# A change to a kernel

A Trainium2 kernel in raw Bass. Each change is traced through the code before it is run; then its result is given, and at the end why.

## The inputs

From the reference program:

~~~python
kernel_name = 'mk_early_fusion_d1_tok_img1024_r4_aae693'
~~~

The reference program's inputs, by name, type and shape:

~~~text
x: float32 [64, 3, 96, 96]
txt: float32 [64, 77, 256]
L0_tok_W: float32 [256, 768]
L0_tok_b: float32 [256]
L0_tok_cls_token: float32 [1, 1, 256]
L0_tok_pos_enc: float32 [1, 37, 256]
L0_attn_W_in: float32 [256, 1024]
L0_attn_conv_w: float32 [512, 4]
L0_attn_conv_b: float32 [512]
L0_attn_W_x: float32 [512, 48]
L0_attn_W_dt: float32 [16, 512]
L0_attn_b_dt: float32 [512]
L0_attn_A_log: float32 [512, 16]
L0_attn_D: float32 [512]
L0_attn_W_out: float32 [512, 256]
L0_ffn_index_b: int32 [512]
L0_ffn_index_t: int32 [512]
L0_ffn_sw1: float32 [128, 256]
L0_ffn_sb1: float32 [128]
L0_ffn_sw2: float32 [128, 256]
L0_ffn_sb2: float32 [128]
L0_ffn_sw3: float32 [256, 128]
L0_ffn_sb3: float32 [256]
L0_ffn_s_ln_g: float32 [128]
L0_ffn_s_ln_b: float32 [128]
L0_ffn_sg_w: float32 [1, 256]
L0_ffn_sg_b: float32 [1]
L0_ffn_eg_w: float32 [8, 256]
L0_ffn_eg_b: float32 [8]
L0_ffn_exp_bias: float32 [8]
L0_ffn_ew1: float32 [8, 128, 256]
L0_ffn_eb1: float32 [8, 128]
L0_ffn_ew2: float32 [8, 128, 256]
L0_ffn_eb2: float32 [8, 128]
L0_ffn_ew3: float32 [8, 256, 128]
L0_ffn_eb3: float32 [8, 256]
L0_ffn_sel_ln_g: float32 [128]
L0_ffn_sel_ln_b: float32 [128]
~~~

## The kernel

This version passes the check below. Parts that the changes do not touch are left out, as marked.

~~~python
from contextlib import ExitStack
import concourse.bass as bass
from concourse import mybir
ALU = mybir.AluOpType
ACT = mybir.ActivationFunctionType
AX = mybir.AxisListType
F32 = mybir.dt.float32
I32 = mybir.dt.int32
P = 128
EPS = 1e-5
BIG = 1e30
A_TOP = -1e-26
ON_POOL = (1, 4, 6, 9, 11, 13)
def fusion_kernel(nc, x_patches, txt_t, tok_w, tok_b, cls_t, pos_t, w_in, conv_w, conv_b, w_x, w_dt, b_dt,
                  a_log, d_skip, w_out, index_b, index_t, sw1, sb1, sw2, sb2, sw3, sb3, s_ln_g, s_ln_b,
                  gate_w, sg_b, eg_b, exp_bias, ew1, eb1, ew2, eb2, ew3, eb3, sel_ln_g, sel_ln_b, out):
    GROUPS, _, FK, IMG2 = x_patches.shape
    SEQ = 2
    IMG = IMG2 // SEQ
    TXT = txt_t.shape[-1]
    T = 1 + IMG + TXT
    TOK = SEQ * T
    DM = out.shape[2]
    DC = DM // P
    DI = d_skip.shape[0] * d_skip.shape[1]
    CH = DI // P
    NQ = 4
    DQ = P // NQ
# ... lines 29 to 33 left out
    TAPS = conv_w.shape[2]
    PAD = TAPS - 1
    R = w_dt.shape[0]
    H = sw3.shape[0]
    BATCH = GROUPS * SEQ
    ROWS = BATCH * T
    XRING, SLOTS, HRING = 8, 2, 4
    LEAD = 3
    M = index_b.shape[0] * index_b.shape[1]
    MT = M // P
    E = gate_w.shape[2] - 1
# ... lines 45 to 51 left out
    out_groups = out.rearrange("(g s) t d -> g t s d", s=SEQ)
    out_rows = out.rearrange("b t d -> (b t) d")
    with ExitStack() as whole:
        def sem(name):
            return whole.enter_context(nc.semaphore(name))
        def sb_in(stack, name, shape, dt=F32):
            return stack.enter_context(nc.sbuf_tensor(name, shape, dt))
        psum = whole.enter_context(nc.psum_tensor("psum", [P, 8, 512], F32))
# ... lines 60 to 70 left out
        with ExitStack() as ctx:
# ... lines 72 to 94 left out
            ident = sb("ident", [P, P])
# ... lines 96 to 135 left out
            ob = sb("ob", [P, SEQ, DM])
            e1 = sb("e1", [P, DC, E * H])
            e2 = sb("e2", [P, DC, E * H])
            e3 = sb("e3", [P, E, DM])
# ... lines 140 to 144 left out
            selb_e = sb("selb_e", [P, E, E])
# ... lines 146 to 155 left out
            hot = sb("hot", [P, MT, E])
# ... lines 157 to 164 left out
            eb1b = in_conv[:, 0:E * H]
            eb2b = in_conv[:, E * H:2 * E * H]
            eb3r = in_conv[0:E, 2 * E * H:2 * E * H + DM]
            eb3x = in_conv[0:E, 2 * E * H + DM:2 * E * H + 2 * DM]
            in_delta = delta4[:].rearrange("p h j c t -> p (h j c t)")
            a2 = in_delta[:, 0:2 * E * H].rearrange("p (m e h) -> p m e h", m=2, e=E)
# ... lines 171 to 173 left out
            at = in_u[:, 0:2 * E * H].rearrange("p (m e h) -> p m e h", m=2, e=E)
            xm = in_u[:, 2 * E * H:2 * E * H + MT * DM].rearrange("p (m d) -> p m d", m=MT)
            in_ring = xr[:].rearrange("p k j t -> p (k j t)")
            a1 = in_ring[:, 0:MT * E * H].rearrange("p (m e h) -> p m e h", m=MT, e=E)
# ... lines 178 to 180 left out
            xmt = cbc[:].rearrange("p a n t -> p (a n t)")[:, 0:DC * MT * P].rearrange("p (k m t) -> p k m t", k=DC, m=MT)
# ... lines 182 to 185 left out
            YB, AB, BB, CB = 4, 5, 6, 7
# ... lines 187 to 212 left out
            gw_in = sem("gw_in")
            ew_in = sem("ew_in")
            eb_in = sem("eb_in")
            pool_c = sem("pool_c")
# ... lines 217 to 223 left out
            xmt_ev = sem("xmt_ev")
            gate_mm = sem("gate_mm")
            gate_act = sem("gate_act")
            gate_step = sem("gate_step")
            hot_mm = sem("hot_mm")
            hot_ev = sem("hot_ev")
            h12_mm = sem("h12_mm")
            a_done = sem("a_done")
            at_done = sem("at_done")
            shared_done = sem("shared_done")
            gated_1 = sem("gated_1")
# ... lines 235 to 237 left out
            eb3_mm = sem("eb3_mm")
            eb3_done = sem("eb3_done")
# ... lines 240 to 246 left out
            GW = [(gw[:], gate_w), (gb[:, 0:1], sg_b.partition_broadcast(P)), (gb[:, 1:], eg_b.partition_broadcast(P)),
                  (xb[:], exp_bias.partition_broadcast(P)), (selg[:], sel_ln_g), (selb[:], sel_ln_b)]
            GW_IN = 16 * len(GW)
            EW = [(e1[:], ew1), (e2[:], ew2), (e3[:], ew3)]
            EW_IN = 16 * len(EW)
            EB = [(eb1b, eb1.partition_broadcast(P)), (eb2b, eb2.partition_broadcast(P)), (eb3r, eb3)]
            EB_IN = 16 * len(EB)
            GATE_STEPS = 17
# ... lines 255 to 304 left out
            x2t_ev = sem("x2t_ev")
# ... lines 306 to 318 left out
            o_done = sem("o_done")
            out_out = sem("out_out")
# ... lines 321 to 339 left out
            def runs(g):
                return not isinstance(g, int) or 0 <= g < GROUPS
            def over_steps(e, body, first=None, ready=None, last=None):
                turns = (GROUPS - 8) // HRING
                for i in range(-2, 3):
                    if i == -2 and first is not None:
                        first()
                    else:
                        body(i, i % HRING)
                    if i == -1 and ready is not None:
                        ready()
# ... lines 351 to 357 stand in the diff
            def product_done(e, i, k):
                if k in ON_POOL:
                    e.wait_ge(c_pool, N_POOL * i + ON_POOL.index(k) + 1)
                else:
                    e.wait_ge(c_dve, N_DVE * i + ON_DVE.index(k) + 1)
            with nc.Block() as block:
                @block.sync
                def _(sp):
                    def load_patches(g):
                        sp.dma_start(xp[:], x_patches[g]).then_inc(xp_in, 16)
                    def load_text(g, r):
                        for s in range(SEQ):
                            sp.dma_start(h0[:, r, :, s * T + 1 + IMG:(s + 1) * T], txt_t[g, :, :, s]).then_inc(txt_in, 16)
                    def keep_u(half):
                        rows = u_scratch[half].rearrange("j d x -> (j d) x")
                        sp.dma_start(rows, u[:, 2 * half:2 * half + 2].rearrange("p c t -> p (c t)")).then_inc(u_out_s[half], 16)
                    def delta_rows(half):
                        return delta_scratch[half].rearrange("j d (z t) -> (j d) z t", t=T)
                    def keep_delta(half):
                        sp.dma_start(delta_rows(half)[:, :, 1:],
                                     delta[:, 2 * half:2 * half + 2].rearrange("p c (s t) -> p (c s) t", s=SEQ)[:, :, 1:]
                                     ).then_inc(delta_out_s[half], 16)
                    def spread(scratch, dst, half, done):
                        rows = scratch[half].rearrange("j d x -> d j x")
                        for q in range(NQ):
                            sp.dma_start(dst[q * DQ:(q + 1) * DQ, half].rearrange("p j c t -> p j (c t)"),
                                         rows).then_inc(done[half], 16)
                    def spread_half(g, half):
                        need(sp, dbu_done, UNITS * (g - 1) + UNITS // 2 * (half + 1))
                        need(sp, exp_done, UNITS * (g - 1) + UNITS // 2 * (half + 1))
                        sp.wait_ge(u_out_s[half], 16 * (g + 1))
                        spread(u_scratch, u4, half, u_in)
                        sp.wait_ge(delta_out_s[half], 16 * (g + 2))
# ... lines 391 to 396 left out
                    def body(i, r):
                        p = (r + 1) % 2
                        if runs(i + 3):
                            sp.wait_ge(tok_mm, i + 3)
                            load_patches(i + 3)
                        if runs(i + 1):
                            sp.wait_ge(dbl_ev, i + 2)
                            sp.dma_start(bc_scratch[p], dbl[0:2 * NS, :]).then_inc(bc_out, 16)
                            sp.wait_ge(bc_out, 16 * (i + 2))
                            rows_out(bbc, p, 0, b_in)
                            rows_out(cbc, p, NS, c_in)
                            for half in range(2):
                                sp.wait_ge(delta_done, 2 * i + 3 + half)
                                keep_delta(half)
                            for half in range(2):
                                sp.wait_ge(u_done, 2 * i + 3 + half)
                                keep_u(half)
                            spread_half(i + 1, 0)
                        if runs(i + 3):
                            need(sp, h2_mm, i)
                            sp.wait_ge(cent_mm, i + 3)
                            load_text(i + 3, (r + 3) % HRING)
                        if runs(i - 3):
                            sp.wait_ge(o_done, i - 2)
                            sp.dma_start(out_groups[i - 3], ob[0:T]).then_inc(out_out, 16)
                        if runs(i - 1):
                            sp.wait_ge(h2_ev, i)
                            sp.dma_start(h2_groups[i - 1], h2[0:T, p]).then_inc(h2_out, 16)
# ... lines 425 to 427 left out
                    for dst, src in token_loads:
                        sp.dma_start(dst, src).then_inc(token_in, 16)
                    load_text(0, 0)
                    for dst, src in conv_loads:
                        sp.dma_start(dst, src).then_inc(conv_in, 16)
                    for dst, src in const_loads:
                        sp.dma_start(dst, src).then_inc(const_in, 16)
                    sp.dma_start(raw[:, 0], index_b).then_inc(idx_in, 16)
                    sp.dma_start(raw[:, 1], index_t).then_inc(idx_in, 16)
                    sp.wait_ge(const_pool, CONST_POOL)
                    for half in range(2):
                        sp.dma_start(delta_scratch[half].rearrange("j d x -> (j d) x"),
                                     delta[:, 2 * half:2 * half + 2].rearrange("p c t -> p (c t)")).then_inc(delta_out_s[half], 16)
                    def experts():
                        for dst, src in GW:
                            sp.dma_start(dst, src).then_inc(gw_in, 16)
                        for dst, src in EW:
                            sp.dma_start(dst, src).then_inc(ew_in, 16)
                    def expert_biases():
                        sp.wait_ge(conv_mm, 2 * GROUPS)
# ... lines 448 to 453 stand in the diff
                def _(pe):
                    def project(p, bank, at):
                        for c in range(2):
                            for k in range(DC):
                                mm = pe.matmul(bank[:, c], win[:, k, at + c * P:at + (c + 1) * P], xh[:, p, k],
                                               start=(k == 0), stop=(k == DC - 1))
                        return mm
                    def tokens(g):
                        pe.wait_ge(xp_in, 16 * (g + 1))
                        need(pe, xs_done, 2 * g)
                        for c in range(DC):
                            for k in range(FK):
                                mm = pe.matmul(tok_ps[:, c], tokw[:, k, c * P:(c + 1) * P], xp[:, k],
                                               start=(k == 0), stop=(k == FK - 1))
                        mm.then_inc(tok_mm, 1)
                    def center(g, r):
                        pe.wait_ge(img_done, g + 1)
                        pe.wait_ge(txt_in, 16 * SEQ * (g + 1))
                        for c in range(DC):
                            for k in range(DC):
                                mm = pe.matmul(pair(CB)[:, c], (cent_d if c == k else neg_mean)[:], h0[:, r, k],
                                               start=(k == 0), stop=(k == DC - 1))
                        mm.then_inc(cent_mm, 1)
                    def var(g):
                        pe.wait_ge(sq_done, g + 1)
                        for k in range(DC):
                            mm = pe.matmul(var_ps, mean_w[:], sq[:, k], start=(k == 0), stop=(k == DC - 1))
                        mm.then_inc(var_mm, 1)
                    def proj_x(g, p, half):
                        if half == 0:
                            pe.wait_ge(xh_done, g + 1)
                        elif runs(g - 4):
                            pe.wait_ge(x2t_ev, g - 3)
# ... lines 487 to 489 left out
                    def convolve(g, half):
# ... lines 491 to 493 left out
                        for c in range(2):
                            at = 2 * half + c
# ... lines 496 to 498 left out
                            mm = pe.matmul(pair(CB)[:, c], conv_d[:, at, TAPS], ones[:], start=False, stop=True)
                        mm.then_inc(conv_mm, 1)
                    def proj_z(g, p, half):
# ... lines 502 to 507 left out
                        project(p, pair(BB), (CH + 2 * half) * P).then_inc(z_mm, 1)
                    def proj_bcdt(g, p):
# ... lines 510 to 516 left out
                        for c in range(CH):
                            mm = pe.matmul(dbl_ps, wx[:, c], xs[:, p, c], start=(c == 0), stop=(c == CH - 1))
                        mm.then_inc(dbl_mm, 1)
                    def proj_delta(g):
# ... lines 521 to 527 left out
                        for half in range(2):
                            for c in range(2):
                                mm = pe.matmul(dt_bank(half)[:, c], wdt[32:33 + R, (2 * half + c) * P:(2 * half + c + 1) * P],
                                               dbl[32:33 + R, :], start=True, stop=True)
                            mm.then_inc(dt_mm, 1)
                        if isinstance(g, int) and g == 0:
                            fold_means()
                    def reduce_states(i, r, k):
# ... lines 536 to 542 left out
                        for j in range(J):
                            mm = pe.matmul(y_ps[j * DQ:(j + 1) * DQ], fold[:], xr[:, k % XRING, j],
                                           start=False, stop=(n == NI - 1))
                        mm.then_inc(red_mm, 1)
                    def out_proj(g, r):
                        pe.wait_ge(y_done, CH // 2 * (g + 1))
                        if runs(g - 2):
                            pe.wait_ge(o_done, g - 1)
                        else:
                            pe.wait_ge(delta_done, 2 * g + 5)
                        for s in range(SEQ):
# ... lines 554 to 556 left out
                            for c in range(CH):
                                mm = pe.matmul(h2_ps[:, s], y[:, r % 2, c, s * T:(s + 1) * T], wout[:, c],
                                               start=False, stop=(c == CH - 1))
                        mm.then_inc(h2_mm, 1)
                    def h2_turn(g):
                        pe.wait_ge(h2n_done, g + 1)
                        if runs(g + 3):
                            pe.wait_ge(delta_done, 2 * g + 8)
                        elif runs(g + 2):
                            pe.wait_ge(sz_done, 2 * GROUPS)
                        else:
                            pe.wait_ge(x2t_ev, g)
                        for k in range(DC):
                            for s in range(SEQ):
                                mm = pe.transpose(x2t_ps[:, k, s], h2n[0:T, s, k * P:(k + 1) * P], ident[0:T, 0:T])
                        mm.then_inc(x2t_mm, 1)
                    def ffn_in(g):
                        pe.wait_ge(x2t_ev, g + 1)
                        if runs(g + 1):
                            pe.wait_ge(h2_ev, g + 2)
                        else:
                            pe.wait_ge(o_done, g)
                        for s in range(SEQ):
                            for k in range(DC):
                                pe.matmul(f12_ps[:, s], x2t[:, k, s], w12[:, k], start=(k == 0), stop=False)
                            mm = pe.matmul(f12_ps[:, s], ones[0:1, 0:T], b12[0:1], start=False, stop=True)
                        mm.then_inc(f12_mm, 1)
                    def v_turn(g):
                        pe.wait_ge(vs_done, g + 1)
                        if runs(g + 4):
                            pe.wait_ge(delta_done, 2 * g + 9)
                        for s in range(SEQ):
                            mm = pe.transpose(vt_ps[:, s], vv[0:T, s], ident[0:T, 0:T])
                        mm.then_inc(vt_mm, 1)
                    def ffn_out(g, p):
                        if not isinstance(g, int) or g == 0:
                            pe.wait_ge(bias_in, 16 * 2 * SEQ)
                        pe.wait_ge(vt_ev, g + 1)
                        for s in range(SEQ):
                            pe.matmul(f3_ps[:, s], plus[0:T + 1], h2[0:T + 1, p, s], start=True, stop=False)
                            mm = pe.matmul(f3_ps[:, s], vt[:, s], w3[:], start=False, stop=True)
                        mm.then_inc(f3_mm, 1)
                    def body(i, r):
                        p = r % 2
                        for k in range(UNITS):
# ... lines 602 to 619 left out
                            if k == 6 and runs(i - 2):
                                h2_turn(i - 2)
# ... lines 622 to 625 left out
                            if k == 11 and runs(i - 2):
                                ffn_in(i - 2)
# ... lines 628 to 647 left out
                    def fold_means():
                        pe.wait_ge(const_in, CONST_IN)
                        pe.wait_ge(const_dve, CONST_DVE)
                        for o in range(DC):
                            for k in range(DC):
                                pe.matmul(psum[:, 0, o * 2 * H:(o + 1) * 2 * H], (cent_d if o == k else neg_mean)[:], w12[:, k],
                                          start=(k == 0), stop=(k == DC - 1))
# ... lines 655 to 675 stand in the diff
                        for k in range(DC):
# ... lines 677 to 723 stand in the diff
                        c, n, v = k // NI, k % NI, UNITS * i + k
                        if k == 0:
                            act.wait_ge(delta_in[0], 16 * NQ * (i + 1))
                        if k == UNITS // 2:
                            act.wait_ge(delta_in[1], 16 * NQ * (i + 1))
                        back = (k - SLOTS) % UNITS
# ... lines 730 to 734 left out
                        for j in range(J):
                            ins = nc.scalar.activation(slot(k)[:, j * TOK:(j + 1) * TOK], delta4[:, c // 2, j, c % 2], ACT.Exp,
                                                       scale=a_neg[:, c, j, n:n + 1])
                        ins.then_inc(exp_done, 1)
                    def center_out(g, p):
                        act.wait_ge(cent_mm, g + 1)
                        nc.scalar.activation(xh[:, p], pair(CB), ACT.Copy).then_inc(cent_done, 1)
                    def square(g):
                        nc.scalar.activation(sq[:], pair(CB), ACT.Square).then_inc(sq_done, 1)
                    def rstd_out(g):
# ... lines 745 to 747 left out
                        nc.scalar.activation(rstd_ps, lnv[:], ACT.Exp, scale=-0.5).then_inc(rstd_done, 1)
# ... lines 749 to 753 left out
                    def x_gate(g, half):
                        act.wait_ge(conv_mm, 2 * g + 1 + half)
                        need(act, delta_done, 2 * g)
                        nc.scalar.activation(x_tanh[:, 2 * half:2 * half + 2], pair(CB), ACT.Tanh).then_inc(xt_done, 1)
                    def z_gate(g, half):
                        act.wait_ge(z_mm, 2 * g + 1 + half)
                        nc.scalar.activation(z_tanh[:], pair(BB), ACT.Tanh).then_inc(zt_done, 1)
# ... lines 761 to 768 left out
                    def softplus_exp(g):
                        act.wait_ge(abs_done, 2 * g + 2)
                        nc.scalar.activation(soft[:], soft[:], ACT.Exp, scale=-1.0).then_inc(spe_done, 1)
# ... lines 772 to 779 left out
                    def ln2_rstd(g):
# ... lines 781 to 783 left out
                        nc.scalar.activation(rs2[0:T], lv2[0:T], ACT.Exp, scale=-0.5).then_inc(rs2_done, 1)
# ... lines 785 to 790 left out
                    def x2t_copy(g):
                        act.wait_ge(x2t_mm, g + 1)
                        nc.scalar.activation(x2t[:], x2t_ps, ACT.Copy).then_inc(x2t_ev, 1)
                    def ffn_tanh(g):
                        act.wait_ge(f12_mm, g + 1)
                        nc.scalar.activation(gate[0:T], f12_ps[:, :, 0:H], ACT.Tanh, scale=0.5).then_inc(th_done, 1)
                    def ln3_rstd(g):
                        act.wait_ge(mv3_done, g + 1)
                        nc.scalar.activation(lv3[0:T], mv3[0:T, :, 1], ACT.Ln, bias=eps[0:T, 0:1]).then_inc(lv3_done, 1)
                        act.wait_ge(lv3_done, g + 1)
                        nc.scalar.activation(rs3[0:T], lv3[0:T], ACT.Exp, scale=-0.5).then_inc(rs3_done, 1)
                    def v_scale(g):
                        act.wait_ge(rs3_done, g + 1)
                        for s in range(SEQ):
                            ins = nc.scalar.activation(vv[0:T, s], vv[0:T, s], ACT.Copy, scale=rs3[0:T, s:s + 1])
                        ins.then_inc(vs_done, 1)
                    def out_copy(g):
                        act.wait_ge(f3_mm, g + 1)
                        need(act, out_out, 16 * g)
                        nc.scalar.activation(ob[0:T], f3_ps, ACT.Copy).then_inc(o_done, 1)
                    def vt_copy(g):
                        act.wait_ge(vt_mm, g + 1)
                        nc.scalar.activation(vt[:], vt_ps, ACT.Copy).then_inc(vt_ev, 1)
                    def body(i, r):
                        p = r % 2
                        for k in range(UNITS):
# ... lines 817 to 853 left out
                            if k == 13 and runs(i - 2):
                                ffn_tanh(i - 2)
# ... lines 856 to 880 left out
                    over_steps(act, body, first, ready)
                    def expert_rstd(m):
                        act.wait_ge(lnm, 2 * m + 2)
                        nc.scalar.activation(mlv[:, m:m + 1], mmv[:, m, 1:2], ACT.Ln, bias=eps[:, 0:1]).then_inc(mlv_done, 1)
                        act.wait_ge(mlv_done, m + 1)
                        nc.scalar.activation(mrs[:, m:m + 1], mlv[:, m:m + 1], ACT.Exp, scale=-0.5).then_inc(mrs_done, 1)
                    def rows_copy(m):
                        act.wait_ge(xmt_mm, m + 1)
                        nc.scalar.activation(xmt[:, :, m], psum[:, YB + m % 2, 0:DC * P].rearrange("p (k t) -> p k t", k=DC),
                                             ACT.Copy).then_inc(xmt_ev, 1)
                    def affine(m):
                        act.wait_ge(hot_rs, 4 * m + 4)
                        for x in range(E):
                            ins = nc.scalar.activation(a1[:, m, x], a1[:, m, x], ACT.Identity,
                                                       bias=ebs[:, m, x:x + 1], scale=ers[:, m, x:x + 1])
                        ins.then_inc(zn_done, 1)
                    def zt_copy(m):
                        act.wait_ge(zt_mm, m + 1)
                        if m >= 2:
# ... lines 900 to 926 stand in the diff
                        v = UNITS * i + k
                        dve.wait_ge(exp_done, v + 1)
                        dve.wait_ge(dbu_done, v + 1)
                        x = xr[:, k % XRING].rearrange("p j t -> p (j t)")
                        nc.vector.tensor_tensor_scan(x if k in ON_POOL else slot(k), slot(k), x, 0.0,
                                                     ALU.mult, ALU.add).then_inc(scan_done, 1)
# ... lines 933 to 941 left out
                    def y_out(g, p, half):
                        dve.wait_ge(red_mm, UNITS * g + 2 * NI * (half + 1))
                        need(dve, h2_mm, g - 1)
                        nc.vector.tensor_tensor(y[:, p, 2 * half:2 * half + 2], pair(YB), sz[:, p, 2 * half:2 * half + 2],
                                                ALU.mult).then_inc(y_done, 1)
                    def image_tokens(g, r):
                        dve.wait_ge(tok_mm, g + 1)
                        nc.vector.tensor_tensor(
                            h0[:, r].rearrange("p c (s t) -> p c s t", s=SEQ)[:, :, :, 1:1 + IMG],
                            tok_ps.rearrange("p c (s t) -> p c s t", s=SEQ),
                            pos[:, :, 1:].unsqueeze(2).to_broadcast([P, DC, SEQ, IMG]), ALU.add).then_inc(img_done, 1)
# ... lines 953 to 957 left out
                    def x_silu(g, p, half):
                        dve.wait_ge(xt_done, 2 * g + 1 + half)
                        need(dve, red_mm, UNITS * (g - 2) + (2 * half + 1) * NI + 1)
                        nc.vector.scalar_tensor_tensor(out=xs[:, p, 2 * half:2 * half + 2], in0=x_tanh[:, 2 * half:2 * half + 2],
                                                       scalar=1.0, in1=pair(CB), op0=ALU.add, op1=ALU.mult).then_inc(xs_done, 1)
                    def z_silu(g, p, half):
                        dve.wait_ge(zt_done, 2 * g + 1 + half)
                        nc.vector.scalar_tensor_tensor(out=sz[:, p, 2 * half:2 * half + 2], in0=z_tanh[:], scalar=1.0,
                                                       in1=pair(BB), op0=ALU.add, op1=ALU.mult).then_inc(sz_done, 1)
                    def delta_out(g):
                        dve.wait_ge(spl_done, g + 1)
                        for half in range(2):
                            need(dve, u_done, 2 * g)
                            need(dve, delta_in[half], 16 * NQ * g)
                            nc.vector.scalar_tensor_tensor(out=delta[:, 2 * half:2 * half + 2], in0=dt_bank(half), scalar=0.0,
                                                           in1=soft[:, 2 * half:2 * half + 2], op0=ALU.max,
                                                           op1=ALU.add).then_inc(delta_done, 1)
# ... lines 975 to 988 left out
                    def ffn_gate(g):
                        dve.wait_ge(th_done, g + 1)
                        nc.vector.scalar_tensor_tensor(out=gate[0:T], in0=gate[0:T], scalar=1.0, in1=f12_ps[:, :, 0:H],
                                                       op0=ALU.add, op1=ALU.mult).then_inc(gate_done, 1)
                        dve.wait_ge(gate_done, g + 1)
                        need(dve, vt_mm, g)
                        nc.vector.scalar_tensor_tensor(out=vv[0:T], in0=gate[0:T], scalar=0.5, in1=f12_ps[:, :, H:],
                                                       op0=ALU.mult, op1=ALU.mult).then_inc(v_done, 1)
                    def ln3_stats(g):
                        dve.wait_ge(v_done, g + 1)
                        for s in range(SEQ):
                            ins = nc.vector.bn_stats(st3[0:T, s], vv[0:T, s])
                        ins.then_inc(st3_done, 1)
                    def ln3_ready(g):
                        dve.wait_ge(st3_done, g + 1)
                        need(dve, lv3_done, g)
                    def ln3_moments(g):
                        for s in range(SEQ):
                            ins = nc.vector.bn_aggr(mv3[0:T, s], st3[0:T, s])
                        ins.then_inc(mv3_done, 1)
# ... lines 1009 to 1077 left out
                    def first():
# ... lines 1079 to 1086 left out
                        for k in range(DC):
                            const(nc.vector.tensor_tensor(
                                h0[:, :, k].rearrange("p a (s t) -> p a s t", s=SEQ)[:, :, :, 0],
                                cls[:, k:k + 1].unsqueeze(2).to_broadcast([P, HRING, SEQ]),
                                pos[:, k, 0:1].unsqueeze(2).to_broadcast([P, HRING, SEQ]), ALU.add))
# ... lines 1092 to 1106 left out
                        const(nc.vector.tensor_tensor(fold[:], ident[:, 0:DQ], ident[:, DQ:2 * DQ], ALU.add))
                        for q in range(2, NQ):
                            dve.wait_ge(const_dve, done[0])
                            const(nc.vector.tensor_tensor(fold[:], fold[:], ident[:, q * DQ:(q + 1) * DQ], ALU.add))
                        const(nc.vector.tensor_scalar(gw3, w3[:], lng[:, 0:1], None, ALU.mult))
                        const(nc.vector.tensor_copy(lnb_row, lnb[:, 0:1].to_broadcast([P, P])))
                        const(nc.vector.tensor_scalar(cent_h, ident[:], -1.0 / H, None, ALU.add))
                        for c in range(CH):
                            const(nc.vector.tensor_scalar(skip_w[:, c], ident[:], dsk[:, c:c + 1], None, ALU.mult))
# ... lines 1116 to 1119 left out
                        assert done[0] == CONST_DVE
                        for half in range(2):
                            dve.wait_ge(delta_out_s[half], 16)
                    def means_out():
                        dve.wait_ge(const_pe, 1)
                        nc.vector.tensor_copy(w12[:], psum[:, 0, 0:2 * DM].rearrange("p (k h) -> p k h", k=DC)).then_inc(const_ev, 1)
# ... lines 1126 to 1134 stand in the diff
                        dve.wait_ge(lnm, 2 * m + 1)
                        nc.vector.bn_aggr(mmv[:, m], mst[:, m]).then_inc(lnm, 1)
                    def expert_rows(m):
                        dve.wait_ge(mrs_done, m + 1)
                        nc.vector.tensor_scalar(xm[:, m], hg[:, m], mmv[:, m, 0:1], mrs[:, m:m + 1],
                                                ALU.subtract, ALU.mult).then_inc(xm_done, 1)
# ... lines 1141 to 1146 left out
                    def choose(ins):
                        steps[0] += 1
                        ins.then_inc(gate_step, 1)
                        dve.wait_ge(gate_step, steps[0])
                    dve.wait_ge(gate_mm, MT)
                    dve.wait_ge(gw_in, GW_IN)
                    choose(nc.vector.tensor_tensor(sc[:], psum[:, CB, 0:MT * (1 + E)].rearrange("p (m e) -> p m e", m=MT),
                                                 gb[:].unsqueeze(1).to_broadcast([P, MT, 1 + E]), ALU.add))
                    dve.wait_ge(gate_act, 1)
                    choose(nc.vector.tensor_scalar(sc[:], sc[:], 1.0, None, ALU.add))
                    choose(nc.vector.reciprocal(sc[:], sc[:]))
                    choose(nc.vector.tensor_tensor(biased[:], sc[:, :, 1:], xb[:].unsqueeze(1).to_broadcast([P, MT, E]), ALU.add))
                    choose(nc.vector.tensor_reduce(best[:], biased[:], AX.X, ALU.max))
                    choose(nc.vector.tensor_tensor(hot[:], biased[:], best[:].unsqueeze(2).to_broadcast([P, MT, E]), ALU.is_equal))
                    dve.wait_ge(pool_c, 5)
                    choose(nc.vector.tensor_tensor(hot[:], hot[:], prio[:].unsqueeze(1).to_broadcast([P, MT, E]), ALU.mult))
                    choose(nc.vector.tensor_reduce(best[:], hot[:], AX.X, ALU.max))
                    choose(nc.vector.tensor_tensor(hot[:], hot[:], best[:].unsqueeze(2).to_broadcast([P, MT, E]), ALU.is_equal))
                    choose(nc.vector.tensor_tensor(biased[:], hot[:], sc[:, :, 1:], ALU.mult))
                    choose(nc.vector.tensor_reduce(two[:, :, 1:2], biased[:], AX.X, ALU.add))
                    choose(nc.vector.tensor_copy(two[:, :, 0:1], sc[:, :, 0:1]))
                    choose(nc.vector.tensor_reduce(best[:], two[:], AX.X, ALU.max))
                    choose(nc.vector.tensor_tensor(two[:], two[:], best[:].unsqueeze(2).to_broadcast([P, MT, 2]), ALU.subtract))
                    dve.wait_ge(gate_act, 2)
                    choose(nc.vector.tensor_reduce(best[:], wts[:], AX.X, ALU.add))
# ... lines 1172 to 1183 stand in the diff
                        nc.vector.scalar_tensor_tensor(out=a1[:, m], in0=at[:, m % 2], scalar=1.0, in1=a1[:, m],
                                                       op0=ALU.add, op1=ALU.mult).then_inc(gated_1, 1)
                        dve.wait_ge(gated_1, m + 1)
                        nc.vector.scalar_tensor_tensor(out=a1[:, m], in0=a1[:, m], scalar=0.5, in1=a2[:, m % 2],
                                                       op0=ALU.mult, op1=ALU.mult).then_inc(ev_done, 1)
                    def stats(m):
                        dve.wait_ge(ev_done, m + 1)
                        for x in range(E):
                            ins = nc.vector.bn_stats(est[:, m, x], a1[:, m, x])
# ... lines 1193 to 1197 left out
                        dve.wait_ge(est_step, 3 * m + 2)
                        nc.vector.tensor_scalar(eve[:, m], emv[:, m, :, 1], EPS, None, ALU.add).then_inc(est_step, 1)
                    def combine(m):
                        nc.vector.scalar_tensor_tensor(out=og[:, m], in0=og[:, m], scalar=wts[:, m, 0:1], in1=hg[:, m],
                                                       op0=ALU.mult, op1=ALU.add).then_inc(part_done, 1)
                        dve.wait_ge(part_done, m + 1)
# ... lines 1204 to 1221 stand in the diff
                        c, n, v = k // NI, k % NI, UNITS * i + k
                        if k == 0:
                            pool.wait_ge(b_in, 16 * NQ * (i + 1))
                            pool.wait_ge(u_in[0], 16 * NQ * (i + 1))
                        if k == UNITS // 2:
# ... lines 1227 to 1259 left out
                    nc.gpsimd.memset(ident[:], 0.0).then_inc(const_pool, 1)
                    nc.gpsimd.memset(mean_w[:], 1.0 / DM).then_inc(const_pool, 1)
# ... lines 1262 to 1269 left out
                    nc.gpsimd.tensor_copy(plus[0:T], ident[0:T, 0:T]).then_inc(const_pool, 1)
                    over_steps(pool, body)
                    nc.gpsimd.memset(half_neg[:], -0.5).then_inc(pool_c, 1)
                    nc.gpsimd.iota(prio_i[:], [[-1, E]], base=E, channel_multiplier=0).then_inc(pool_c, 1)
                    nc.gpsimd.memset(selb_e[:], 0.0).then_inc(pool_c, 1)
                    pool.wait_ge(pool_c, 3)
                    pool.wait_ge(gw_in, GW_IN)
                    nc.gpsimd.tensor_copy(selb_e[:].rearrange("p a b -> p (a b)")[:, 0:E * E:E + 1],
                                          selb[:].to_broadcast([P, E])).then_inc(pool_c, 1)
                    nc.gpsimd.tensor_copy(prio[:], prio_i[:]).then_inc(pool_c, 1)
                    pool.wait_ge(exp_done, UNITS * GROUPS)
                    pool.wait_ge(idx_step, IDX_STEPS)
                    pool.wait_ge(h2_out, 16 * GROUPS)
# ... lines 1283 to 1286 left out
                    pool.wait_ge(dbu_done, UNITS * GROUPS)
                    pool.wait_ge(out_out, 16 * GROUPS)
# ... lines 1289 to 1295 left out
                    nc.gpsimd.tensor_tensor(og, og, hg, ALU.subtract).then_inc(shared_done, 1)
                    def rstd_of(m):
# ... lines 1298 to 1300 left out
                        pool.wait_ge(gate_step, GATE_STEPS)
                        nc.gpsimd.tensor_tensor(ers[:, m], ers[:, m], hot[:, m], ALU.mult).then_inc(hot_rs, 1)
# ... lines 1303 to 1318 left out
def kernel(**inputs):
# ... lines 1320 to 1326 left out
    B, C, HW, _ = a["x"].shape
    PATCH, SEQ = 16, 2
    S = HW // PATCH
    G = B // SEQ
    DM = a["tok_W"].shape[0]
    R = a["attn_W_dt"].shape[0]
    E, H, _ = a["ffn_ew1"].shape
# ... lines 1334 to 1359 left out
    T = 1 + S * S + a["txt"].shape[1]
# ... lines 1361 to 1364 left out
~~~

## The check

Each version is built for the chip and then run in the instruction-level simulator with its race detector on. The run must end, and the outputs must be finite and agree with the reference within bounds. A version can fail by a data race, a semaphore race, a deadlock, NaN or inf, wrong values, a read of memory that it has not written, or a refusal by the build. The simulator fills memory that was never written with NaN and refuses most reads of bytes that still belong to an earlier tile.

## Change 1, to the kernel above

~~~diff
--- before.py
+++ after.py
@@ -351,7 +351,7 @@
                 with e.Fori(0, turns) as turn:
                     for j in range(HRING):
                         body(HRING * turn + 3 + j, (3 + j) % HRING)
-                for i in range(3 + HRING * turns, GROUPS + 3):
+                for i in range(3 + HRING * turns, GROUPS + 1):
                     body(i, i % HRING)
                     if i == GROUPS - 1 and last is not None:
                         last()
@@ -448,6 +448,9 @@
                         for dst, src in EB:
                             sp.dma_start(dst, src).then_inc(eb_in, 16)
                     over_steps(sp, body, None, experts, expert_biases)
+                    for g in (GROUPS - 2, GROUPS - 1):
+                        sp.wait_ge(o_done, g + 1)
+                        sp.dma_start(out_groups[g], ob[0:T]).then_inc(out_out, 16)
                     sp.wait_ge(h2_out, 16 * GROUPS)
                     sp.wait_ge(out_out, 16 * GROUPS)
                 @block.tensor
@@ -655,21 +658,13 @@
                         pe.matmul(psum[:, 1, 0:DM], cent_h, gw3, start=True, stop=True)
                         pe.matmul(psum[:, 1, DM:2 * DM], lnb_row, w3[:], start=True, stop=True).then_inc(const_pe, 1)
                     over_steps(pe, body, first)
-                    pe.wait_ge(gw_in, GW_IN)
-                    pe.wait_ge(ew_in, EW_IN)
-                    pe.wait_ge(pool_c, 4)
-                    pe.wait_ge(x2t_ev, GROUPS)
-                    for x in range(E):
-                        mm = pe.matmul(psum[0:E, BB, 0:DM], selb_e[:, x], e3[:, x], start=(x == 0), stop=(x == E - 1))
-                    mm.then_inc(eb3_mm, 1)
+                    ga, gz = GROUPS - 2, GROUPS - 1
                     def turn_rows(m):
                         pe.wait_ge(xm_done, m + 1)
-                        if m == 1:
-                            pe.wait_ge(o_done, GROUPS)
-                        if m >= 2:
-                            pe.wait_ge(xmt_ev, m - 1)
+                        if m >= 1:
+                            pe.wait_ge(xmt_ev, m)
                         for k in range(DC):
-                            mm = pe.transpose(psum[:, YB + m % 2, k * P:(k + 1) * P], xm[:, m, k * P:(k + 1) * P], ident[:])
+                            mm = pe.transpose(psum[:, YB, k * P:(k + 1) * P], xm[:, m, k * P:(k + 1) * P], ident[:])
                         mm.then_inc(xmt_mm, 1)
                     def gates(m):
                         pe.wait_ge(xmt_ev, m + 1)
@@ -677,47 +672,74 @@
                             mm = pe.matmul(psum[:, CB, m * (1 + E):(m + 1) * (1 + E)], xmt[:, k, m], gw[:, k],
                                            start=(k == 0), stop=(k == DC - 1))
                         mm.then_inc(gate_mm, 1)
-                    def hidden(m):
-                        for j, w in ((0, e1), (1, e2)):
-                            if m >= 1:
-                                pe.wait_ge(a_done, 2 * m - 1 + j)
-                            for half in range(2):
-                                for k in range(DC):
-                                    mm = pe.matmul(psum[:, 2 * j + half, :], xmt[:, k, m], w[:, k, half * 512:(half + 1) * 512],
-                                                   start=(k == 0), stop=(k == DC - 1))
-                            mm.then_inc(h12_mm, 1)
-                    def out_of(m):
+                    def hidden(m, j):
+                        if m >= 1:
+                            pe.wait_ge(a_done, 2 * m - 1 + j)
+                        for half in range(2):
+                            for k in range(DC):
+                                mm = pe.matmul(psum[:, 2 * j + half, :], xmt[:, k, m],
+                                               (e1, e2)[j][:, k, half * 512:(half + 1) * 512],
+                                               start=(k == 0), stop=(k == DC - 1))
+                        mm.then_inc(h12_mm, 1)
+                    def turn_hot():
+                        pe.wait_ge(gate_step, GATE_STEPS)
+                        for m in range(MT):
+                            mm = pe.transpose(psum[0:E, CB, m * P:(m + 1) * P], hot[:, m], ident[:])
+                        mm.then_inc(hot_mm, 1)
+                    def bias_rows():
+                        pe.wait_ge(pool_c, 4)
+                        pe.wait_ge(x2t_ev, GROUPS)
+                        for x in range(E):
+                            mm = pe.matmul(psum[0:E, BB, 0:DM], selb_e[:, x], e3[:, x], start=(x == 0), stop=(x == E - 1))
+                        mm.then_inc(eb3_mm, 1)
+                    def turn_out(m):
                         pe.wait_ge(zn_done, m + 1)
                         if m >= 1:
                             pe.wait_ge(zt_ev, m)
+                        else:
+                            pe.wait_ge(o_done, GROUPS)
                         for x in range(E):
                             mm = pe.transpose(psum[:, 4 + x // 4, (x % 4) * P:(x % 4 + 1) * P], a1[:, m, x], ident[:])
                         mm.then_inc(zt_mm, 1)
+                    def expert_out(m):
                         if m >= 1:
                             pe.wait_ge(res_done, m)
                         else:
                             pe.wait_ge(eb3_done, 1)
+                            pe.wait_ge(hot_ev, 1)
                         pe.matmul(psum[:, 6, 0:DM], hot_t[:, m], eb3x, start=True, stop=False)
                         pe.wait_ge(zt_ev, m + 1)
                         for x in range(E):
                             mm = pe.matmul(psum[:, 6, 0:DM], zt[:, m % 2, x], e3[:, x], start=False, stop=(x == E - 1))
                         mm.then_inc(e3_mm, 1)
+                    v_turn(ga)
+                    ffn_out(ga, ga % 2)
+                    pe.wait_ge(gw_in, GW_IN)
+                    pe.wait_ge(ew_in, EW_IN)
                     turn_rows(0)
                     for m in range(1, MT):
                         turn_rows(m)
                         gates(m - 1)
                     gates(MT - 1)
-                    hidden(0)
-                    pe.wait_ge(gate_step, GATE_STEPS)
-                    for m in range(MT):
-                        mm = pe.transpose(psum[0:E, CB, m * P:(m + 1) * P], hot[:, m], ident[:])
-                    mm.then_inc(hot_mm, 1)
-                    hidden(1)
-                    pe.wait_ge(hot_ev, 1)
-                    for m in range(MT):
-                        if m + 2 < MT:
-                            hidden(m + 2)
-                        out_of(m)
+                    h2_turn(gz)
+                    hidden(0, 0)
+                    ffn_in(gz)
+                    hidden(0, 1)
+                    turn_hot()
+                    bias_rows()
+                    hidden(1, 0)
+                    v_turn(gz)
+                    hidden(1, 1)
+                    ffn_out(gz, gz % 2)
+                    hidden(2, 0)
+                    hidden(2, 1)
+                    turn_out(0)
+                    hidden(3, 0)
+                    hidden(3, 1)
+                    for m in range(1, MT):
+                        turn_out(m)
+                        expert_out(m - 1)
+                    expert_out(MT - 1)
                 @block.scalar
                 def _(act):
                     def exps(i, p, k):
@@ -900,27 +922,44 @@
                             act.wait_ge(e3_mm, m - 1)
                         nc.scalar.activation(zt[:, m % 2].rearrange("p (a e) t -> p a (e t)", a=2), psum[:, 4:6, :],
                                              ACT.Copy, scale=selg[:, 0:1]).then_inc(zt_ev, 1)
+                    def gate_tanh(m):
+                        act.wait_ge(a_done, 2 * m + 1)
+                        if m >= 2:
+                            act.wait_ge(gated_1, m - 1)
+                        nc.scalar.activation(at[:, m % 2], a1[:, m], ACT.Tanh, scale=0.5).then_inc(at_done, 1)
+                    ga, gz = GROUPS - 2, GROUPS - 1
+                    ln3_rstd(ga)
+                    v_scale(ga)
+                    vt_copy(ga)
+                    out_copy(ga)
                     expert_rstd(0)
                     for m in range(1, MT):
                         expert_rstd(m)
                         rows_copy(m - 1)
                     rows_copy(MT - 1)
+                    x2t_copy(gz)
                     act.wait_ge(gate_step, 1)
                     nc.scalar.activation(sc[:], sc[:], ACT.Exp, scale=-1.0).then_inc(gate_act, 1)
                     act.wait_ge(gate_step, GATE_STEPS - 3)
                     nc.scalar.activation(wts[:], two[:], ACT.Exp).then_inc(gate_act, 1)
+                    ffn_tanh(gz)
+                    gate_tanh(0)
                     act.wait_ge(hot_mm, 1)
                     nc.scalar.activation(hot_t.rearrange("p m t -> p (m t)"), psum[0:E, CB, :], ACT.Copy).then_inc(hot_ev, 1)
-                    for m in range(MT):
-                        act.wait_ge(a_done, 2 * m + 1)
-                        if m >= 2:
-                            act.wait_ge(gated_1, m - 1)
-                        nc.scalar.activation(at[:, m % 2], a1[:, m], ACT.Tanh, scale=0.5).then_inc(at_done, 1)
-                        if m >= 1:
-                            affine(m - 1)
-                            zt_copy(m - 1)
-                    affine(MT - 1)
-                    zt_copy(MT - 1)
+                    ln3_rstd(gz)
+                    v_scale(gz)
+                    vt_copy(gz)
+                    gate_tanh(1)
+                    out_copy(gz)
+                    affine(0)
+                    gate_tanh(2)
+                    zt_copy(0)
+                    affine(1)
+                    gate_tanh(3)
+                    for m in range(1, MT):
+                        zt_copy(m)
+                        if m + 1 < MT:
+                            affine(m + 1)
                 @block.vector
                 def _(dve):
                     def scan(i, k):
@@ -1126,9 +1165,6 @@
                         nc.vector.tensor_copy(w3[:], psum[:, 1, 0:DM]).then_inc(const_ev, 1)
                         nc.vector.tensor_tensor(b3[:], psum[:, 1, DM:2 * DM], b3[:], ALU.add).then_inc(const_ev, 1)
                     over_steps(dve, body, first)
-                    dve.wait_ge(eb_in, EB_IN)
-                    dve.wait_ge(eb3_mm, 1)
-                    nc.vector.tensor_tensor(eb3x, psum[0:E, BB, 0:DM], eb3r, ALU.add).then_inc(eb3_done, 1)
                     def expert_stats(m):
                         dve.wait_ge(hg_in[m], 16)
                         nc.vector.bn_stats(mst[:, m], hg[:, m]).then_inc(lnm, 1)
@@ -1172,12 +1208,11 @@
                     choose(nc.vector.reciprocal(best[:], best[:]))
                     choose(nc.vector.tensor_tensor(wts[:], wts[:], best[:].unsqueeze(2).to_broadcast([P, MT, 2]), ALU.mult))
                     assert steps[0] == GATE_STEPS
-                    def bias_in_of(m):
-                        for j, (a, b) in enumerate(((a1[:, m], eb1b), (a2[:, m % 2], eb2b))):
-                            dve.wait_ge(h12_mm, 2 * m + j + 1)
-                            nc.vector.tensor_tensor(a.rearrange("p (c e) h -> p c (e h)", c=2),
-                                                    psum[:, 2 * j:2 * j + 2, :],
-                                                    b.rearrange("p (c n) -> p c n", c=2), ALU.add).then_inc(a_done, 1)
+                    def bias_of(m, j):
+                        a, b = ((a1[:, m], eb1b), (a2[:, m % 2], eb2b))[j]
+                        dve.wait_ge(h12_mm, 2 * m + j + 1)
+                        nc.vector.tensor_tensor(a.rearrange("p (c e) h -> p c (e h)", c=2), psum[:, 2 * j:2 * j + 2, :],
+                                                b.rearrange("p (c n) -> p c n", c=2), ALU.add).then_inc(a_done, 1)
                     def gated(m):
                         dve.wait_ge(at_done, m + 1)
                         dve.wait_ge(a_done, 2 * m + 2)
@@ -1204,18 +1239,26 @@
                         dve.wait_ge(e3_mm, m + 1)
                         nc.vector.scalar_tensor_tensor(out=res[:, m], in0=psum[:, 6, 0:DM], scalar=wts[:, m, 1:2], in1=og[:, m],
                                                        op0=ALU.mult, op1=ALU.add).then_inc(res_done, 1)
-                    bias_in_of(0)
+                    gz = GROUPS - 1
+                    dve.wait_ge(eb_in, EB_IN)
+                    bias_of(0, 0)
+                    ffn_gate(gz)
+                    ln3_stats(gz)
+                    ln3_ready(gz)
+                    ln3_moments(gz)
+                    bias_of(0, 1)
+                    dve.wait_ge(eb3_mm, 1)
+                    nc.vector.tensor_tensor(eb3x, psum[0:E, BB, 0:DM], eb3r, ALU.add).then_inc(eb3_done, 1)
                     gated(0)
                     stats(0)
-                    dve.wait_ge(shared_done, 1)
                     for m in range(1, MT):
-                        bias_in_of(m)
+                        bias_of(m, 0)
+                        bias_of(m, 1)
                         gated(m)
                         stats(m)
-                        if m >= 2:
-                            combine(m - 2)
-                    combine(MT - 2)
-                    combine(MT - 1)
+                    dve.wait_ge(shared_done, 1)
+                    for m in range(MT):
+                        combine(m)
                 @block.gpsimd
                 def _(pool):
                     def dbu(i, p, k):
~~~

### Trace

1. The diff in order.
 - `over_steps`: the tail range ends at `GROUPS + 1`, not `GROUPS + 3`, for every engine.
 - sync: two added stores of `ob`, for groups GROUPS-2 and GROUPS-1, on `o_done` and `out_out`.
 - tensor: the bias product moves into `bias_rows` (bank BB=6). `turn_rows` writes `psum[:, YB, ...]` for every m and waits `xmt_ev` m; the `o_done` wait moves to `turn_out(0)`. `hidden` is split by j (banks 0-1, 2-3). `h2_turn`, `ffn_in`, `v_turn` and `ffn_out` of ga/gz are woven in.
 - scalar: `gate_tanh` is factored out; ga/gz stages are woven in; `zt_copy` and `affine` are reordered.
 - vector: the `eb3x` add moves, `bias_in_of` becomes `bias_of(m, j)`, gz stages are added, and `shared_done` and `combine` move to the end.

2. Which stages does the shorter tail drop? The last body is i = GROUPS. There `runs(i - 2)` serves ga = GROUPS-2 and `runs(i - 3)` serves GROUPS-3. Lost are the i-2 stages of gz and the i-3 stages of ga and gz. `h2_turn(i - 2)`, `ffn_in(i - 2)` and `ffn_tanh(i - 2)` therefore need gz only, and each is re-added once. The out store at i-3 is re-added for ga and gz, each with `sp.wait_ge(o_done, g + 1)`. `last` fires at i = GROUPS-1, which is still in range. `runs(i - 1)` at i = GROUPS still issues the final `h2_out`, so it reaches 16·GROUPS. The exact steps of `v_turn`, `ln3_*` and the second layer norm are left out; the added list agrees with the printed ones.

3. `ob` has one buffer. `out_copy(gz)` has `need(act, out_out, 16 * g)` with g = GROUPS-1, so the ga store completes before the overwrite. `out_out` reaches 16·GROUPS for the pool's wait. That closes.

4. Could the weave deadlock? PE: `v_turn(ga)` needs `vs_done` from ACT `v_scale(ga)`, second in ACT's new tail after `ln3_rstd(ga)`. `gates(MT-1)` needs `xmt_ev` 4 from `rows_copy(3)`, issued before `x2t_copy(gz)`, which needs `h2_turn(gz)`, issued by PE after the gates. ACT then waits `gate_step` 1 and 14, which DVE reaches from `gate_mm` 4 and `gate_act` 1. `hidden(0, 0)` has no wait, `ffn_in(gz)` needs `x2t_ev` GROUPS, and `hidden(0, 1)` needs none. DVE runs `bias_of(0, 0)` (`h12_mm` 1), then `ffn_gate(gz)` (`th_done` from `ffn_tanh(gz)`), the ln3 steps, then `bias_of(0, 1)` (`h12_mm` 2) and `eb3_mm`. ACT's `gate_tanh(0)` needs `a_done` 1, already given. All of this advances.

5. Middle and last trips. `hidden(1, 0)` needs `a_done` 1, `hidden(1, 1)` 2, `hidden(2, j)` 3 and 4, `hidden(3, j)` 5 and 6. `turn_out(0)` needs `zn_done` 1 from `affine(0)`, which needs pool's `hot_rs`. Pool reaches `rstd_of` after `out_out` 16·GROUPS, which follows `out_copy(gz)`, earlier on ACT than `affine(0)`. `gate_tanh(2)` needs `a_done` 5 and precedes `zt_copy(0)`; `bias_of(2, 0)` needs `hidden(2, 0)`, which PE issues before `turn_out(0)`. `gate_tanh(3)` needs `a_done` 7 from `bias_of(3, 0)`, fed by `hidden(3, 0)`, which follows `turn_out(0)` only. `expert_out(1)` needs `res_done` 1 from `combine(0)`, reached after `stats(3)`, which needs `at_done` 4. `zt_copy(2)` needs `e3_mm` 1. No cycle appears.

6. The row transposes. PE now writes
 `pe.transpose(psum[:, YB, k * P:(k + 1) * P], xm[:, m, ...], ident[:])`, bank 4 for m = 0, 1, 2, 3. Who reads it? `rows_copy(m)`, outside every hunk:
 `nc.scalar.activation(xmt[:, :, m], psum[:, YB + m % 2, 0:DC * P]...`.
 Trip m = 0 reads bank 4, the transpose of tile 0: right. Trip m = 1 waits `xmt_mm` 2 and reads bank 5, while the transpose of tile 1 sits in bank 4. Trip m = 2 reads bank 4, right. Trip m = 3 reads bank 5 again. Does any hunk alter `rows_copy`? The scalar hunk starts inside `zt_copy`, below it, and its first lines are context; the previous hunk ends at `exps`. The read keeps `m % 2`.

7. What does bank 5 hold then? No line of the new schedule writes a row transpose there. The removed line `if m == 1: pe.wait_ge(o_done, GROUPS)` guarded the old use of bank 5, which indicates the FFN output `f3_ps` lies there, and `ffn_out(ga)` has just written it. Tiles 1 and 3 of `xmt` thus receive leftovers from the token pipeline.

8. Is that misplaced read also a race? `ffn_out(ga)` is followed by `f3_mm`, which ACT's `out_copy(ga)` awaits before `rows_copy`. PE's next FFN write, `ffn_in(gz)`, waits `x2t_ev` GROUPS, incremented by ACT `x2t_copy(gz)` after `rows_copy(3)`. `h2_turn(gz)` does come earlier on PE, but its `x2t_ps` sits where `bias_rows` writes, by that block's `x2t_ev` wait, so BB. DVE's reads of the FFN input for ga finish before `ln3_rstd(ga)` through `mv3_done`. As the Trainium skill's PSUM page puts it, engines sharing a bank and quadrant must be kept apart; these waits do so. Bank 4 is safe too: `turn_rows(1)` waits `xmt_ev` 1 and `turn_rows(3)` waits `xmt_ev` 3.

9. Could the stale read be of unwritten bytes? `rows_copy` takes 128 partitions by DC·P columns. The FFN result covers only T partitions, but the per-group projections and turns use the token banks at full height with 2·TOK columns. The bank map is left out, so NaN in a corner cannot be excluded; finite leftovers are likelier.

10. Consequence. `gates(1)` and `gates(3)` multiply leftover data by `gw`, so `hot`, `wts` and the expert choice for tiles 1 and 3 come from wrong rows; `hidden(1, j)` and `hidden(3, j)` use the same. `combine` puts those results into `res` for half of the indexed tokens. `xm` is layer-normed data and bears no relation to leftovers, so the error is far above rounding.

11. Remaining places. `turn_out(0)` writes banks 4 and 5 after `o_done` GROUPS, which closes the FFN bank. `expert_out(0)` waits `eb3_done` 1 before overwriting bank 6, and `hot_ev` before using `hot_t`. Aliases such as `zt` and `og` are in left-out lines and decide nothing here.

12. Forecast: the run should end without deadlock, and the printed waits order the moved accesses. The certain fault on every schedule is the bank mismatch, bank 4 written and bank 5 read for m = 1 and 3, giving finite but wrong outputs. NaN from unwritten PSUM or a hidden-bank race is a lesser possibility.

Verdict before the run: it gives wrong values (chance of passing: 3 in 100).

### Result

The version produced NaN or inf.

~~~text
NonfiniteError: dt.float32@sc_set:[[36, 128], [1, 36]]_acted has 2 nonfinite elements, 0.043402777777777776%
~~~

## Trying a fix

Step 6 found the fault: `rows_copy` still reads `YB + m % 2`. The 2 nonfinite elements of `sc_set`, of 128 by 36, are likely overflow in `ACT.Exp` on leftover logits; a NaN row would spoil nine. The copy must read `YB`, since `turn_rows` now writes `YB` for every m.

~~~diff
--- before.py
+++ after.py
@@ -909,5 +909,5 @@
                     def rows_copy(m):
                         act.wait_ge(xmt_mm, m + 1)
-                        nc.scalar.activation(xmt[:, :, m], psum[:, YB + m % 2, 0:DC * P].rearrange("p (k t) -> p k t", k=DC),
+                        nc.scalar.activation(xmt[:, :, m], psum[:, YB, 0:DC * P].rearrange("p (k t) -> p k t", k=DC),
                                              ACT.Copy).then_inc(xmt_ev, 1)
                     def affine(m):
~~~

Every `rows_copy(m)` now reads the bank that `turn_rows(m)` wrote, after `xmt_mm` m + 1, and the next transpose waits for `xmt_ev`. No count or space changes. What remains is a fault that the early stop hid: the woven stages of `gz` depend on left-out bank and SBUF maps, where a race could still stand. The printed waits speak against one. Chance of passing: 84 in 100.

The patched version passed the check.

The run confirms the one-line patch, which was not run on a chip. It cures the fault and gives up nothing of the change. The forecast says "What remains is a fault that the early stop hid"; the run showed none. Writing `YB + m % 2` in `turn_rows` again would be another place. The old `o_done` wait for `GROUPS` could not come back with it, since `ffn_out(gz, gz % 2)` comes later on the tensor engine.

## Why change 1 failed

The deciding rule comes from the code: writer and reader must name the same bank. Before the change both used `YB + m % 2`; the `o_done` wait guarded the first use of bank 5, and `pe.wait_ge(xmt_ev, m - 1)` the reuse of each bank. A chip is harmed too, since tiles 1 and 3 are gated and computed from wrong rows (not run).

The trace in hindsight. Steps 6 and 7 found the cause. Step 12 went wrong in naming how it surfaces: it expects "finite but wrong outputs". Step 10 says rightly that "`gates(1)` and `gates(3)` multiply leftover data by `gw`", but passes directly to `hot` and `wts`.

The trace assumed that leftovers stay finite through the gate. No step visited the arithmetic of `nc.scalar.activation(sc[:], sc[:], ACT.Exp, scale=-1.0)`, where a strongly negative score overflows. The printed line shows an Exp with no clamp, and the check lists NaN or inf as a failure of its own. Overflow stays likely, not shown: the message does not say inf or NaN.

Step 9 looked for nonfinite data only in unwritten PSUM, and its claim of full-height writes with "2·TOK columns" rests on no printed line for bank 5. In the patched version `rows_copy` reads bank `YB` only, in the columns that the transposes fill. The deadlock steps stand.

To carry over. When a change moves a write or a read to another bank or slot, compare the index in every writer and reader of that data, also those outside the hunks; then follow the wrong data through each operation that can give inf or NaN, such as an Exp of an unbounded input, since the run can stop there before any output is compared.
